# Finer-grained loading of x and q, and Vector-engine statistics rewritten as per-column tensor_scalar

A Trainium2 kernel in raw Bass, reviewed for correctness before it was run.

## The reference

~~~python
import numpy as np
import jax
import jax.numpy as jnp
def _softmax(x, axis=-1):
    return jax.nn.softmax(x, axis=axis)
def _gelu(x):
    return jax.nn.gelu(x, approximate=True)
def _silu(x):
    return jax.nn.silu(x)
def _sigmoid(x):
    return jax.nn.sigmoid(x)
def _layernorm(x, axis=-1, eps=1e-5):
    m = jnp.mean(x, axis=axis, keepdims=True)
    v = jnp.var(x, axis=axis, keepdims=True)
    return (x - m) / jnp.sqrt(v + eps)
def _scatter_add(tgt, idx, src, axis=0):
    return tgt.at[idx].add(src)
def _segment_sum(src, seg, n):
    return jax.ops.segment_sum(src, seg, n)
kernel_name = 'mk_conv_preact_d1_conv_nchw256_f8da57'
def setup_inputs(seed: int = 0):
    np.random.seed(seed)
    _w = jnp.asarray
    def _rec_inputs():
        import jax
        import jax.numpy as jnp
        _gk = jax.random.key(seed)
        x = 7.22e-05 + 1 * jax.random.normal(jax.random.fold_in(_gk, 1), (8, 256, 64, 64), jnp.float32)
        return x
    x = _rec_inputs()
    def _L0_conv_setup():
        import jax, jax.numpy as jnp
        import numpy as np
        H = 8
        DK = 64
        L = 64
        BN_EPS = 1e-05
        def calc_reindexing_tensor(l, Lr):
            x = jnp.arange(l)[:, None, None]
            i = jnp.arange(l)[None, :, None]
            r = jnp.arange(-(Lr - 1), Lr)[None, None, :]
            return ((i - x == r) & (jnp.abs(i - x) <= Lr)).astype(jnp.float32)
        key = jax.random.key(seed)
        ks = jax.random.split(key, 6)
        b, c, x, y = (8, 256, 64, 64)
        dim_hidden = H * DK
        return {'img': jax.random.normal(ks[0], (b, c, x, y), jnp.float32), 'w_qkv': jax.random.normal(ks[1], (dim_hidden * 3, c), jnp.float32) * 0.02, 'w_out': jax.random.normal(ks[2], (c, dim_hidden), jnp.float32) * 0.02, 'b_out': jnp.zeros((c,), jnp.float32), 'rel_rows': jax.random.normal(ks[3], (2 * L - 1, DK), jnp.float32), 'rel_columns': jax.random.normal(ks[4], (2 * L - 1, DK), jnp.float32), 'bn_gamma': jnp.ones((DK,), jnp.float32), 'bn_beta': jnp.zeros((DK,), jnp.float32)}
    _L0_conv_all = _L0_conv_setup()
    _L0_conv_in = {k: v for k, v in _L0_conv_all.items() if k in ('w_qkv', 'w_out', 'b_out', 'rel_rows', 'rel_columns', 'bn_gamma', 'bn_beta', )}
    del _L0_conv_all
    return {
        "x": x,
        "L0_conv_w_qkv": _L0_conv_in["w_qkv"],
        "L0_conv_w_out": _L0_conv_in["w_out"],
        "L0_conv_b_out": _L0_conv_in["b_out"],
        "L0_conv_rel_rows": _L0_conv_in["rel_rows"],
        "L0_conv_rel_columns": _L0_conv_in["rel_columns"],
        "L0_conv_bn_gamma": _L0_conv_in["bn_gamma"],
        "L0_conv_bn_beta": _L0_conv_in["bn_beta"],
    }
def reference(x, L0_conv_w_qkv, L0_conv_w_out, L0_conv_b_out, L0_conv_rel_rows, L0_conv_rel_columns, L0_conv_bn_gamma, L0_conv_bn_beta):
    import jax
    import jax.numpy as jnp
    def _L0_conv_ref(img, w_qkv, w_out, b_out, rel_rows, rel_columns, bn_gamma, bn_beta):
        import jax, jax.numpy as jnp
        import numpy as np
        H = 8
        DK = 64
        L = 64
        BN_EPS = 1e-05
        def calc_reindexing_tensor(l, Lr):
            x = jnp.arange(l)[:, None, None]
            i = jnp.arange(l)[None, :, None]
            r = jnp.arange(-(Lr - 1), Lr)[None, None, :]
            return ((i - x == r) & (jnp.abs(i - x) <= Lr)).astype(jnp.float32)
        b, c, x, y = img.shape
        m = x * y
        qkv = jnp.einsum('bcxy,oc->boxy', img, w_qkv)
        q, k, v = jnp.split(qkv, 3, axis=1)
        q = q.reshape(b * H, DK, m)
        k = k.reshape(b * H, DK, m)
        v = v.reshape(b * H, DK, m)
        k = jax.nn.softmax(k, axis=-1)
        context = jnp.einsum('ndm,nem->nde', k, v)
        content_out = jnp.einsum('nde,ndm->nem', context, q)
        content_out = content_out.reshape(b * H, DK, x, y)
        q4 = q.reshape(b * H, DK, x, y)
        v4 = v.reshape(b * H, DK, x, y)
        Ix = calc_reindexing_tensor(x, L)
        Px = jnp.einsum('xir,rd->xid', Ix, rel_rows)
        Sx = jnp.einsum('ndxy,xid->nixy', q4, Px)
        Yh = jnp.einsum('nixy,neiy->nexy', Sx, v4)
        mean = Yh.mean(axis=(0, 2, 3), keepdims=True)
        var = Yh.var(axis=(0, 2, 3), keepdims=True)
        Yh = (Yh - mean) * jax.lax.rsqrt(var + BN_EPS)
        Yh = Yh * bn_gamma[None, :, None, None] + bn_beta[None, :, None, None]
        Iy = Ix if x == y else calc_reindexing_tensor(y, L)
        Py = jnp.einsum('yir,rd->yid', Iy, rel_columns)
        Sy = jnp.einsum('ndxy,yid->nixy', q4, Py)
        rel_pos_out = jnp.einsum('nixy,nexi->nexy', Sy, Yh)
        out = content_out + rel_pos_out
        out = out.reshape(b, H * DK, x, y)
        return jnp.einsum('bcxy,oc->boxy', out, w_out) + b_out[None, :, None, None]
    def _gn(v, G=32, eps=1e-5):
        B_, C_, H_, W_ = v.shape
        g = v.reshape(B_, G, C_ // G, H_, W_)
        m = jnp.mean(g, axis=(2, 3, 4), keepdims=True)
        s = jnp.var(g, axis=(2, 3, 4), keepdims=True)
        return ((g - m) / jnp.sqrt(s + eps)).reshape(v.shape)
    def _ln_c(v, eps=1e-6):
        m = jnp.mean(v, axis=1, keepdims=True)
        s = jnp.var(v, axis=1, keepdims=True)
        return (v - m) / jnp.sqrt(s + eps)
    def _ln_t(v, eps=1e-5):
        m = jnp.mean(v, axis=-1, keepdims=True)
        s = jnp.var(v, axis=-1, keepdims=True)
        return (v - m) / jnp.sqrt(s + eps)
    def _to_tokens(v):
        B_, C_, H_, W_ = v.shape
        return v.reshape(B_, C_, H_ * W_).transpose(0, 2, 1)
    def _from_tokens(t, like):
        B_, C_, H_, W_ = like.shape
        return t.transpose(0, 2, 1).reshape(B_, C_, H_, W_)
    x = x + _L0_conv_ref(_gn(x), L0_conv_w_qkv, L0_conv_w_out, L0_conv_b_out, L0_conv_rel_rows, L0_conv_rel_columns, L0_conv_bn_gamma, L0_conv_bn_beta)
    return x
_drawn_inputs = setup_inputs
def setup_inputs(seed=0):
    import zlib
    import numpy as np
    out = dict(_drawn_inputs(seed))
    spreads = {'L0_conv_b_out': (0.0, 0.8), 'L0_conv_bn_gamma': (1.0, 0.2), 'L0_conv_bn_beta': (0.0, 0.1)}
    factors = {}
    for name, (base, spread) in spreads.items():
        noise = np.random.default_rng([zlib.crc32(name.encode()), seed]).standard_normal(out[name].shape)
        drawn = base * np.exp(spread * noise) if base else spread * noise
        out[name] = jnp.asarray(drawn.astype(out[name].dtype))
    for name, factor in factors.items():
        out[name] = (out[name] * factor).astype(out[name].dtype)
    return out
~~~

## The kernel before

This version passed the check below.

Parts that the change does not touch are left out, as marked.

~~~python
from contextlib import ExitStack
import concourse.bass as bass
from concourse import mybir
F32 = mybir.dt.float32
F16 = mybir.dt.float16
ALU = mybir.AluOpType
ACT = mybir.ActivationFunctionType
AX = mybir.AxisListType
P = 128
GN_EPS = 1e-5
BN_EPS = 1e-5
TINY = 1e-30
BANKS = 6
BANKS2 = 8
BANK = 512
YST = 4
YB = 2
XB = 2
def attention_kernel(nc, x, w_qkv_t, w_out_t, b_out, rel_rows_t, rel_cols_t, gamma, beta,
                     ident_in, group_in, parity_in, out):
    NB, C, H, W = x.shape
    CC = C // P
    DK = rel_rows_t.shape[0]
    HID = w_out_t.shape[0]
    HP = HID // P
    PIX = H * W
    HALF = W // 2
    NT = NB * HP
    NREL = 2 * W - 1
# ... lines 30 to 32 left out
    q_dram = nc.dram_tensor("q_scratch", (NT, 2, DK, 2, 2, H * HALF), F16, kind="Internal").ap()
    y_dram = nc.dram_tensor("y_scratch", (NT, 2, HALF, 2, DK, H), F32, kind="Internal").ap()
    c_dram = nc.dram_tensor("ctx_scratch", (NT, P, DK), F32, kind="Internal").ap()
    TERMS = ((0, 0), (0, 1), (1, 0))
    KV, Q, SX, YH = 16, 8, 8, 8
# ... lines 38 to 54 left out
    NF = len(loop_turn)
    SHIFT = len(first_turn) - NF
# ... lines 57 to 64 left out
    with ExitStack() as top:
        def sb(name, shape, dt, c=top):
            return c.enter_context(nc.sbuf_tensor(name, list(shape), dt))
        def ps(name, shape, c=top):
            return c.enter_context(nc.psum_tensor(name, list(shape), F32))
        def sem(name, c=top):
            return c.enter_context(nc.semaphore(name))
        bank = ps("bank", [P, BANKS2, BANK])
        CTX, SMALL = BANKS, BANKS + 1
# ... lines 74 to 103 left out
        with ExitStack() as st, nc.Block() as block:
# ... lines 105 to 115 left out
            s_const = sem("s_const", st)
            @block.sync
            def _(sp):
                sp.dma_start(w_f[:, :, :], w_qkv_t.rearrange("(a p) n -> p a n", p=P)).then_inc(s_ld, 16)
                sp.dma_start(wo_f[:, :, :], w_out_t.rearrange("(a p) n -> p a n", p=P)).then_inc(s_ld, 16)
                sp.dma_start(ident[:, :], ident_in[:, :]).then_inc(s_ld, 16)
                sp.dma_start(group[:, :], group_in[:, :]).then_inc(s_ld, 16)
                sp.dma_start(parity[:, :], parity_in[:, :]).then_inc(s_ld, 16)
                for g in range(2):
                    sp.dma_start(rel_in[g * 64:g * 64 + 64, 0, :], rel_rows_t[:, :]).then_inc(s_ld, 16)
                    sp.dma_start(rel_in[g * 64:g * 64 + 64, 1, :], rel_cols_t[:, :]).then_inc(s_ld, 16)
                for c in range(CC):
                    sp.dma_start(x_f[:, c, :], x_chunks[0, c]).then_inc(x_in, 16)
                for g in range(2):
                    half = slice(g * 64, g * 64 + 64)
                    sp.dma_start(gam[half, :], gamma.rearrange("(e o) -> e o", o=1),
                                 allow_slow_non_contiguous=True).then_inc(s_const, 16)
                    sp.dma_start(bet[half, :], beta.rearrange("(e o) -> e o", o=1),
                                 allow_slow_non_contiguous=True).then_inc(s_const, 16)
                sp.dma_start(bias[:, :], b_out.rearrange("(c p) -> p c", p=P),
                             allow_slow_non_contiguous=True).then_inc(s_const, 16)
                sp.wait_ge(s_ld, 144)
                sp.wait_ge(s_const, 80)
            @block.gpsimd
            def _(pool):
                pool.wait_ge(s_mx, 4)
                pool.partition_all_reduce(scale_all[:, :], mx[:, :], P, bass.bass_isa.ReduceOp.max).then_inc(s_all, 1)
                pool.memset(minus_half[:, :], -0.5).then_inc(s_all, 1)
            @block.vector
            def _(dve):
# ... lines 146 to 161 left out
                dve.wait_ge(s_all, 1)
                dve.tensor_scalar(scale_all[:, :], scale_all[:, :], TINY, None, ALU.max).then_inc(s_sc, 1)
                dve.wait_ge(s_sc, 1)
                dve.reciprocal(inv_all[:, :], scale_all[:, :]).then_inc(s_sc, 1)
                dve.tensor_tensor(factors[:, 1:2], scale_all[:, 0:1], scale_all[:, 0:1], ALU.mult).then_inc(s_sc, 1)
                dve.tensor_tensor(factors[:, 2:3], scale_all[:, 0:1], scale_all[:, 2:3], ALU.mult).then_inc(s_sc, 1)
                dve.wait_ge(s_sc, 4)
                dve.tensor_tensor(factors[:, 0:1], scale_all[:, 0:1], inv_all[:, 2:3], ALU.mult).then_inc(s_sc, 1)
                dve.tensor_tensor(factors[:, 1:2], factors[:, 1:2], scale_all[:, 1:2], ALU.mult).then_inc(s_sc, 1)
                dve.tensor_tensor(factors[:, 2:3], factors[:, 2:3], scale_all[:, 3:4], ALU.mult).then_inc(s_sc, 1)
                for k, (src, hi, lo) in enumerate(((w_f[:, :, :], w_hi[:, :, :], w_lo[:, :, :]),
                                                   (rr_f[:, :], rr_hi[:, :], rr_lo[:, :]))):
                    dve.wait_ge(s_hi, k + 1)
                    dve.scalar_tensor_tensor(lo, src, inv_all[:, k:k + 1], hi,
                                             ALU.mult, ALU.subtract).then_inc(s_sc, 1)
                dve.wait_ge(s_hi, 3)
                dve.scalar_tensor_tensor(rc_rest[0:64, 0:NREL], rel_in[0:64, 1, :], inv_all[0:64, 2:3],
                                         rc_both[0:64, 0:NREL], ALU.mult, ALU.subtract).then_inc(s_sc, 1)
                dve.wait_ge(s_sc, 10)
            @block.scalar
# ... lines 182 to 186 left out
        with p1, nc.Block() as block:
# ... lines 188 to 192 left out
            VW = P + 2
# ... lines 194 to 242 left out
            NXC = 4
            XC = PIX // NXC
            XR = H // NXC
            NBN = 16 + 1 + 2 + 2 + 1 + 4 + 2
# ... lines 247 to 260 left out
            TURN_MAX, COLUMN_MAX, SPREAD_MAX, COPY_MAX = 4, 5, 7, 8
            SHIFT_AT = {9: 0, 11: 1, 13: 2, 15: 3}
            EXP_AT = {11: 0, 13: 1, 15: 2, 17: 3}
            P_HI_AT = {13: 0, 15: 1, 17: 2, 19: 3}
            P_LO_AT = {17: 0, 19: 1, 21: 2, 23: 3}
            def x_piece(c, j):
                return x_f[:, c, j * XC:j * XC + XC].rearrange("p (x g y) -> p g x y", g=2, y=HALF)
            def turns(eng, turn):
                turn(0, first_turn)
                for b in range(1, NB - 1):
                    turn(b, loop_turn)
                turn(NB - 1, final_turn)
            xh_kv = [t[:, :, :, :, :].rearrange("p c g x y -> p c y (g x)") for t in (x_hi, x_lo)]
            w_kv = [t[:, :, HID:3 * HID].rearrange("p c (t n) -> p c t n", t=2) for t in (w_hi, w_lo)]
            @block.sync
            def _(sp):
                def load_x(index):
                    for c in range(CC):
                        sp.dma_start(x_f[:, c, :], x_chunks[index, c]).then_inc(x_in, 16)
                sp.sem_inc(q_st, 128)
                sp.sem_inc(ctx_st, 16)
                for s in range(YST):
                    sp.sem_inc(y_st[s], 16)
                def store_y(b, hp, i):
                    sp.wait_ge(freed, evacuated(b, ("yh", hp, i)))
                    k, g = i // 2, i % 2
                    sp.dma_start(y_dram[b * HP + hp, g, 8 * k:8 * k + 8].rearrange("y h e x -> (h e) y x"),
                                 yst[:, i % YST, :, :]).then_inc(y_st[i % YST], 16)
                def store_context(t):
                    sp.wait_ge(ctx_out, t * 3 + 4)
                    sp.dma_start(c_dram[t], cst[:, :]).then_inc(ctx_st, 16)
                def turn(b, order):
                    if order is not final_turn:
                        sp.wait_ge(x_lo_done, (b + 1) * (CC * NXC))
                        load_x(b + 1)
                    else:
                        sp.wait_ge(x_lo_done, NB * (CC * NXC))
                        for k in range(YST):
                            sp.wait_ge(y_st[k], 16 * (1 + 2 * YH // YST))
                        load_y(sp, 0, 0)
                        load_y(sp, 0, 1)
                    for hp in range(HP):
                        before = order is not first_turn or hp > 0
                        def store_q(h2):
                            sp.wait_ge(freed, evacuated(b, ("q", hp, Q - 1 if hp == HP - 1 else 4 * h2 + 3)))
                            for part, src in enumerate((q_hi, q_lo)):
                                for g in range(2):
                                    sp.dma_start(q_dram[b * HP + hp].rearrange("l d h g n -> l g h d n")[part, g, h2],
                                                 src[g * 64:g * 64 + 64, h2, :, :, :].rearrange("p a y x -> p (a y x)")
                                                 ).then_inc(q_st, 16)
                        def store_ys(*which):
                            for i in which:
                                if before:
                                    store_y(b, hp - 1, i)
                        store_ys(0, 1)
                        if hp < HP - 1:
                            store_q(0)
                        store_ys(2, 3)
                        if before:
                            store_context(b * HP + (hp - 1))
                        store_ys(4, 5)
                        if hp == HP - 1:
                            store_q(0)
                        store_q(1)
                        store_ys(6, 7)
                    if order is final_turn:
                        for i in range(YH):
                            store_y(b, HP - 1, i)
                        store_context(b * HP + (HP - 1))
                turns(sp, turn)
                sp.wait_ge(q_st, 128 * (NT + 1))
                sp.wait_ge(ctx_st, 16 * (NT + 1))
                for s in range(YST):
                    sp.wait_ge(y_st[s], 16 * (NT * YH // YST + 1))
                sp.wait_ge(x_in, 16 * CC * NB)
            @block.tensor
            def _(pe):
                def pairs(outs, lhs, rhs, first, last, **kw):
                    for n, (a, m) in enumerate(TERMS):
                        mm = pe.matmul(outs, lhs[a], rhs[m], start=first and n == 0,
                                       stop=last and n == 2, **kw)
                    return mm
                def gn_groups(nth):
                    pe.wait_ge(bn_done, nth * NBN + 21)
                    pe.matmul(gn_ps[:, 0:4], group[:, :], mv[:, :, :].rearrange("p c k -> p (c k)"),
                              start=True, stop=True).then_inc(gn_sum, 1)
                pe.sem_inc(ctx_done, 1)
# ... lines 348 to 361 left out
                def turn(b, order):
                    for n, (kind, hp, i) in enumerate(order):
                        N = at(b, (kind, hp, i))
# ... lines 365 to 418 left out
                        for h, j in chain(order, n):
# ... lines 420 to 423 left out
                            if j == TURN_MAX:
                                if order is first_turn and h == 0:
                                    pe.wait_ge(bn_done, 22)
                                if h == 3 and order is not final_turn:
                                    pe.wait_ge(bn_done, (b + 1) * NBN + 22)
                                pe.wait_ge(kmax_done, t * 3 + 3)
                                pe.transpose(small_ps[:, 0:P], kmax[:, :], ident[:, :]).then_inc(small, 1)
# ... lines 431 to 441 left out
            def _(act):
                def split_x(nth, piece):
                    act.wait_ge(x_norm, nth * 8 + piece * CC + 1)
                    act.activation(x_hi[:, 0, :, piece * XR:piece * XR + XR, :], x_piece(0, piece),
                                   ACT.Copy).then_inc(x_hi_a, 1)
# ... lines 447 to 493 left out
            def context_out(dve, t):
# ... lines 495 to 498 left out
                for g in range(2):
                    s = slice(g * 64, g * 64 + 64)
                    dve.tensor_scalar(cst[s, :], ctx_ps[s, g * 64:g * 64 + 64], cden[s, 0:1], factors[s, 0:1],
                                      ALU.mult, ALU.mult).then_inc(ctx_out, 1)
            @block.vector
            def _(dve):
                dve.memset(v_hi[:, 0, :, P:VW], 1.0).then_inc(init, 1)
                dve.memset(v_hi[:, 1, :, P:VW], 1.0).then_inc(init, 1)
                dve.memset(v_lo[:, 0, :, P:VW], 0.0).then_inc(init, 1)
                dve.memset(v_lo[:, 1, :, P:VW], 0.0).then_inc(init, 1)
                dve.sem_inc(freed, BANKS)
                dve.sem_inc(ctx_out, 1)
                def image_stats(b, hp):
                    n = (b if hp > 0 else b - 1) * 4
                    dve.wait_ge(freed, evacuated(b, ("yh", hp, YH - 1)))
                    dve.memset(spare[:, 0:2], 0.0).then_inc(y_stats, 1)
                    dve.bn_aggr(ymv[:, :], ybn[:, :, :, :].rearrange("p h i s -> p (h i s)")).then_inc(y_stats, 1)
                    dve.wait_ge(y_stats, n + 2)
                    dve.scalar_tensor_tensor(ymv[:, 1:2], ymv[:, 0:1], ymv[:, 0:1], ymv[:, 1:2],
                                             ALU.mult, ALU.add).then_inc(y_stats, 1)
                    dve.wait_ge(y_stats, n + 3)
                    dve.tensor_tensor(acc[:, :], acc[:, :], ymv[:, :], ALU.add).then_inc(y_stats, 1)
                def gn_stats(nth, k):
                    c, j = k // 8, k % 8
                    if k % 8 == 0:
                        dve.wait_ge(x_in, nth * 16 * CC + 16 * CC)
                    dve.bn_stats(bn6[:, c, j, :], x_f[:, c, j * 512:j * 512 + 512]).then_inc(bn_done, 1)
                def gn_channels(nth):
                    base = nth * NBN
                    dve.wait_ge(bn_done, base + 16)
                    dve.memset(spare[:, 0:2], 0.0).then_inc(bn_done, 1)
                    for c in range(CC):
                        dve.bn_aggr(mv[:, c, :], bn6[:, c, :, :].rearrange("p a b -> p (a b)")).then_inc(bn_done, 1)
                    dve.wait_ge(bn_done, base + 19)
                    for c in range(CC):
                        dve.scalar_tensor_tensor(mv[:, c, 1:2], mv[:, c, 0:1], mv[:, c, 0:1], mv[:, c, 1:2],
                                                 ALU.mult, ALU.add).then_inc(bn_done, 1)
                def gn_scale(nth):
                    base = nth * NBN + 21
                    dve.wait_ge(gn_sum, nth + 1)
                    dve.tensor_copy(gs[:, :, :].rearrange("p c k -> p (c k)"), gn_ps[:, 0:4]).then_inc(bn_done, 1)
                    dve.wait_ge(bn_done, base + 1)
                    dve.tensor_tensor(rstd[:, :], gs[:, :, 0], gs[:, :, 0], ALU.mult).then_inc(bn_done, 1)
                    dve.wait_ge(bn_done, base + 2)
                    dve.tensor_tensor(rstd[:, :], gs[:, :, 1], rstd[:, :], ALU.subtract).then_inc(bn_done, 1)
                    dve.wait_ge(bn_done, base + 3)
                    dve.tensor_scalar(rstd[:, :], rstd[:, :], 0.0, None, ALU.max).then_inc(bn_done, 1)
                    dve.wait_ge(bn_done, base + 4)
                    dve.tensor_scalar(rstd[:, :], rstd[:, :], GN_EPS, None, ALU.add).then_inc(bn_done, 1)
                def gn_bias(nth):
                    base = nth * NBN + 21
                    dve.wait_ge(gn_root, nth + 1)
                    dve.tensor_tensor(nbias[:, :], gs[:, :, 0], rstd[:, :], ALU.mult).then_inc(bn_done, 1)
                    dve.wait_ge(bn_done, base + 6)
                    dve.tensor_scalar(nbias[:, :], nbias[:, :], -1.0, None, ALU.mult).then_inc(bn_done, 1)
                def gn_apply(nth, k):
                    c, j = k % CC, k // CC
                    if k == 0:
                        dve.wait_ge(bn_done, nth * NBN + NBN)
                    s = x_f[:, c, j * XC:j * XC + XC]
                    dve.tensor_scalar(s, s, rstd[:, c:c + 1], nbias[:, c:c + 1],
                                      ALU.mult, ALU.add).then_inc(x_norm, 1)
                def split_x(nth, j):
                    s = slice(j * XR, j * XR + XR)
                    dve.wait_ge(x_norm, nth * 8 + (CC * j + 2))
                    dve.tensor_copy(x_hi[:, 1, :, s, :], x_piece(1, j)).then_inc(x_hi_b, 1)
                    dve.wait_ge(x_hi_a, nth * NXC + (j + 1))
                    dve.tensor_tensor(x_lo[:, 0, :, s, :], x_piece(0, j), x_hi[:, 0, :, s, :],
                                      ALU.subtract).then_inc(x_lo_done, 1)
                for k in range(16):
                    gn_stats(0, k)
# ... lines 570 to 576 left out
                def turn(b, order):
                    for n, (kind, hp, i) in enumerate(order):
# ... lines 579 to 581 left out
                        if kind == "kv":
                            v = src.rearrange("p (j t n) -> p j t n", j=2, t=2)
                            dve.tensor_tensor(v_lo[:, hp % 2, 2 * i:2 * i + 2, 0:P], v[:, :, 1, :],
                                              v_hi[:, hp % 2, 2 * i:2 * i + 2, 0:P], ALU.subtract).then_inc(freed, 1)
                            if i % 8 == 7:
                                j = i // 8
# ... lines 588 to 592 left out
                                dve.tensor_tensor(m, k_f[:, hp % 2, 16 * j:16 * j + 8, :], k_f[:, hp % 2, 16 * j + 8:16 * j + 16, :],
                                                  ALU.max).then_inc(kmax_step, 1)
                                dve.wait_ge(kmax_step, t * 6 + j * 3 + 1)
                                dve.tensor_tensor(m[:, 0:4, :], m[:, 0:4, :], m[:, 4:8, :], ALU.max).then_inc(kmax_step, 1)
                                dve.wait_ge(kmax_step, t * 6 + j * 3 + 2)
                                dve.tensor_tensor(m[:, 0:2, :], m[:, 0:2, :], m[:, 2:4, :], ALU.max).then_inc(kmax_step, 1)
                                dve.wait_ge(kmax_step, t * 6 + j * 3 + 3)
                                dve.tensor_tensor(kmax[:, :] if j == 0 else m[:, 0, :], m[:, 0, :], m[:, 1, :],
                                                  ALU.max).then_inc(kmax_done, 1)
                            if i == KV - 1:
                                dve.wait_ge(kmax_done, t * 3 + 2)
                                dve.tensor_tensor(kmax[:, :], kmax[:, :], k_max[:, 0, :], ALU.max).then_inc(kmax_done, 1)
                            if hp in (1, 2) and i >= 8 and order is not final_turn:
                                gn_stats(b + 1, (hp - 1) * 8 + (i - 8))
# ... lines 607 to 610 left out
                        elif kind == "q":
                            x0, h2 = q_item(hp, i)
                            own = slice(x0 // XB, (x0 + 16) // XB)
                            dve.tensor_tensor(q_lo[:, h2, own, :, :], src.rearrange("p (a x y) -> p a y x", x=XB, y=HALF),
                                              q_hi[:, h2, own, :, :], ALU.subtract).then_inc(freed, 1)
                        elif kind == "sx":
                            s = slice(8 * i, 8 * i + 8)
                            dve.tensor_tensor(sx_lo[:, :, s], src.rearrange("p (x h) -> p h x", x=8), sx_hi[:, :, s],
                                              ALU.subtract).then_inc(freed, 1)
                        else:
                            if i == 0 and hp % HP == 0 and not (order is first_turn):
                                dve.wait_ge(y_stats, b * 4)
                            dve.bn_stats(ybn[:, hp % HP, i, :], src).then_inc(freed, 1)
                            if hp % HP == HP - 1 and i == YH - 1:
                                image_stats(b, hp)
                        for h, j in chain(order, n):
                            th = b * HP + h
                            if j == COLUMN_MAX:
# ... lines 629 to 632 left out
                                dve.tensor_scalar(diag, ident[:, :], colmax[:, 0:1], None,
                                                  ALU.mult).then_inc(max_done, 1)
                            if j == COPY_MAX:
                                dve.wait_ge(small, th * 2 + 2)
# ... lines 637 to 650 left out
            def _(pool):
                def split_x(nth, j):
                    pool.wait_ge(x_hi_b, nth * NXC + (j + 1))
                    s = slice(j * XR, j * XR + XR)
                    pool.tensor_tensor(x_lo[:, 1, :, s, :], x_piece(1, j), x_hi[:, 1, :, s, :],
                                       ALU.subtract).then_inc(x_lo_done, 1)
                def gn_power(nth):
                    pool.wait_ge(bn_done, nth * NBN + 26)
                    pool.tensor_tensor(rstd[:, :], rstd[:, :], minus_half[:, 0:CC], ALU.pow).then_inc(gn_root, 1)
                gn_power(0)
                for j in range(NXC):
                    split_x(0, j)
                def shift(t, slot, j):
# ... lines 664 to 666 left out
                    pool.tensor_tensor(kk, kk, negmax[:, :].unsqueeze(1).to_broadcast([P, 8, P]),
                                       ALU.add).then_inc(shifted, 1)
                def split_p(t, slot, j):
                    pool.wait_ge(p_hi_done, t * 4 + (j + 1))
                    s = slice(8 * j, 8 * j + 8)
                    pool.tensor_tensor(p_lo[:, s, :], k_f[:, slot, s, :], p_hi[:, s, :],
                                       ALU.subtract).then_inc((p_lo_a, p_lo_b)[j // 2], 1)
                def turn(b, order):
                    for n, (kind, hp, i) in enumerate(order):
# ... lines 676 to 685 left out
        SY, RO, PR = 8, 8, CC * 8
        SY_BEFORE = (0, 2, 5, 8)
# ... lines 688 to 724 left out
        YC = 4
        XY = H // YC
        XA = XY // YB
        XS = 8
        DVE_NORM = (3,)
        FIRST_SPLITS = {("sy", 5): (0,), ("sy", 7): (1,), ("ro", 1): (2, 3)}
        with ExitStack() as p2, nc.Block() as block:
# ... lines 732 to 762 left out
            c_in = sem("c_in", p2)
            x_in = [sem(f"xr_in{s}", p2) for s in range(XS)]
            y_norm = sem("y_norm", p2)
            y_norm_b = sem("y_norm_b", p2)
            yb_hi_done = sem("yb_hi_done", p2)
            yb_lo_done = sem("yb_lo_done", p2)
            cb_hi_done = sem("cb_hi_done", p2)
            cb_lo_done = sem("cb_lo_done", p2)
            out_st = [sem(f"out_st{s}", p2) for s in range(XS)]
            w_split = sem("w_split", p2)
            @block.sync
            def _(sp):
                def load_q(b, hp, c):
                    x0 = c * XY
                    for part in range(2):
                        rows = slice(part * 64, part * 64 + 64)
                        sp.dma_start(q2[rows, hp % 2, :, :, x0 // XB:(x0 + XY) // XB, :, :].rearrange("p h g a y x -> p (h g) (a y x)"),
                                     q_dram[b * HP + hp].rearrange("l d h g n -> l d (h g) n")
                                     [part, :, :, x0 * HALF:(x0 + XY) * HALF]).then_inc(q_in[hp % 2], 16)
                def load_context(b, hp):
                    for part in range(2):
                        sp.dma_start(c_f[part * 64:part * 64 + 64, :, :],
                                     c_dram[b * HP + hp].rearrange("(h d) e -> d h e", h=2)).then_inc(c_in, 16)
                def load_residual(b, image, u):
                    m, nn = u % CC, u // CC
                    sp.wait_ge(out_st[u % XS], b * (PR // XS * 16) + (image * (PR // XS) + u // XS + 1) * 16)
                    sp.dma_start(x_res[:, u % XS, :], x_chunks[b + image, m][:, nn * BANK:(nn + 1) * BANK]
                                 ).then_inc(x_in[u % XS], 16)
                for s in range(XS):
                    sp.sem_inc(out_st[s], 16)
                for c in range(YC):
                    load_q(0, 0, c)
                load_context(0, 0)
                for c in range(YC):
                    load_q(0, 1, c)
                sp.wait_ge(cb_lo_done, 1)
                load_context(0, 1)
                sp.dma_start(wo_f, w_out_t.rearrange("(a p) n -> p a n", p=P)).then_inc(w_in, 16)
                sp.wait_ge(yb_lo_done, YC)
                load_y(sp, 0, 2, range(2))
                def turn(b, order):
                    for hp in range(HP):
                        more = order is not final_turn2 or hp + 2 < HP
                        for i in range(RO):
                            if i % 2 == 1:
                                sp.wait_ge(filled, at2(b, ("ro", hp, i)) + 1)
                            if i % 2 == 1 and more:
                                load_q(b, hp + 2, i // 2)
                                if i < 7:
                                    load_y(sp, b, hp + 2, range(i + 1, i + 3))
                            if i == RO - 1 and (order is not final_turn2 or hp + 3 < HP):
                                sp.wait_ge(yb_lo_done, (b * HP + (hp + 2)) * YC)
                                load_y(sp, b, hp + 3, range(2))
                            if i == 1 and more:
                                sp.wait_ge(cb_lo_done, b * HP + (hp + 2))
                                load_context(b, hp + 2)
                            if hp == HP - 2 and i % 2 == 1:
                                if order is first_turn2 and i == 1:
                                    sp.wait_ge(w_split, 3)
                                for u in range(i - 1, i + 1):
# ... lines 823 to 833 left out
                for s in range(XS):
                    sp.wait_ge(out_st[s], 16 * (NB * PR // XS + 1))
            @block.tensor
            def _(pe):
# ... lines 838 to 840 left out
                pe.wait_ge(stat, 9)
                pe.matmul(small_ps[:, P:2 * P], ones[:, :], st[:, :, :].rearrange("p s e -> p (s e)"),
                          start=True, stop=True).then_inc(stat_ps, 1)
                def turn(b, order):
                    for n, (kind, hp, i) in enumerate(order):
                        t = b * HP + hp
                        r = bank_of2(order, n)
                        pe.wait_ge(freed, at2(b, (kind, hp, i)) + 1)
                        if order is first_turn2 and r == SMALL and n < BANKS2:
                            pe.wait_ge(stat, 10)
                        if kind == "sy":
                            if i == 0:
                                pe.wait_ge(q_in[hp % 2], (b * 2 + (hp // 2 + 1)) * (32 * YC))
                            for j in range(8):
                                y = 8 * i + j
                                for k, table in enumerate((rc_both, rc_rest)):
                                    for h in range(2):
                                        mm = pe.matmul(bank[h * 64:h * 64 + 64, r, j * 64:j * 64 + 64],
                                                       table[:, W - 1 - y:W - 1 - y + 64],
                                                       q2[:, hp % 2, h, y // HALF, :, y % HALF, :],
                                                       start=k == 0, stop=k == 1)
                        elif kind == "ro":
                            if i == 0:
                                pe.wait_ge(cb_lo_done, t + 1)
                                pe.wait_ge(freed, evacuated2(b, ("sy", hp, SY - 1)))
                            if i % 2 == 1:
                                continue
                            pe.wait_ge(yb_lo_done, t * YC + (i // 2 + 1))
                            pe.wait_ge(freed, at2(b, (kind, hp, i)) + 2)
                            banks = (r, (r + 1) % BANKS2)
# ... lines 871 to 896 left out
                        else:
# ... lines 898 to 902 left out
                            if hp == -1 and m == 0:
                                pe.wait_ge(freed, b * NF2 + (SHIFT2 + loop_turn2.index(("ro", HP - 1, nn)) - NF2 + BANKS2 + 1))
                            for h in range(HP):
                                for k, (a, mo) in enumerate(TERMS):
# ... lines 907 to 912 left out
            def _(act):
# ... lines 914 to 916 left out
                def split_piece(t, hp, c):
                    if isinstance(t, int) and t == 0 and c in DVE_NORM:
                        act.wait_ge(y_norm_b, 2 * (c - DVE_NORM[0]) + 2)
                    else:
                        act.wait_ge(y_norm, t * (2 * YC) + (2 * c + 2))
                    act.activation(yb_hi[:, c * XA:(c + 1) * XA, :, :],
                                   y_f[:, hp % 2, :, c * XY:(c + 1) * XY].rearrange("p e (a x) -> p a e x", x=YB),
# ... lines 924 to 930 left out
                LATER = 3
                def turn(b, order):
                    for n, (kind, hp, i) in enumerate(order):
                        t = b * HP + hp
                        src = bank[:, bank_of2(order, n), :]
                        if kind == "pr":
                            act.wait_ge(x_in[i % XS], b * (PR // XS * 16) + (hp * (PR // XS) + i // XS + 1) * 16)
                            act.activation(x_res[:, i % XS, :], x_res[:, i % XS, :], ACT.Identity,
                                           bias=bias[:, i % CC:i % CC + 1]).then_inc(hi_done, 1)
# ... lines 940 to 963 left out
            def _(dve):
                dve.memset(cb_rest[64:128, :, :, :], 0.0).then_inc(init, 1)
                dve.sem_inc(freed, BANKS2)
                dve.wait_ge(stat_ps, 1)
                dve.tensor_scalar(ev[:, :], small_ps[:, 0:2], 0.5 / NB, None, ALU.mult).then_inc(stat, 1)
                dve.wait_ge(stat, 1)
                dve.scalar_tensor_tensor(var[:, :], ev[:, 0:1], ev[:, 0:1], ev[:, 1:2],
                                         ALU.mult, ALU.subtract).then_inc(stat, 1)
                dve.wait_ge(stat, 2)
                dve.tensor_scalar(var[:, :], var[:, :], factors[:, 1:2], factors[:, 1:2],
                                  ALU.mult, ALU.mult).then_inc(stat, 1)
                dve.wait_ge(stat, 3)
                dve.tensor_scalar(var[:, :], var[:, :], -1.0, 0.0, ALU.mult, ALU.max).then_inc(stat, 1)
                dve.wait_ge(stat, 4)
                dve.tensor_scalar(var[:, :], var[:, :], BN_EPS, None, ALU.add).then_inc(stat, 1)
                dve.wait_ge(root, 1)
                dve.scalar_tensor_tensor(mul[:, :], var[:, :], factors[:, 1:2], gam[:, :],
                                         ALU.mult, ALU.mult).then_inc(stat, 1)
                dve.wait_ge(stat, 6)
                dve.scalar_tensor_tensor(nadd[:, :], ev[:, 0:1], mul[:, 0:1], bet[:, :],
                                         ALU.mult, ALU.subtract).then_inc(stat, 1)
                dve.tensor_scalar(st[:, 0, :], fold[:, 0, :], mul[:, 0:1], None, ALU.mult).then_inc(stat, 1)
                dve.wait_ge(stat, 7)
                dve.tensor_scalar(st[:, 1, :], fold[:, 0, :], nadd[:, 0:1], -1.0, ALU.mult, ALU.mult).then_inc(stat, 1)
                dve.wait_ge(stat_ps, 2)
                dve.tensor_scalar(y_norm_by[:, :, :].rearrange("p s e -> p (s e)"), small_ps[:, P:2 * P], 0.5, None,
                                  ALU.mult).then_inc(stat, 1)
                def split_context(t, hp):
                    dve.wait_ge(cb_hi_done, t + 1)
                    dve.tensor_tensor(cb_rest[0:64, hp % 2, :, :], c_f[0:64, :, :], cb_both[0:64, hp % 2, :, :],
                                      ALU.subtract).then_inc(cb_lo_done, 1)
                def normalise_first(c):
                    yy = y_f[:, 0, :, c * XY:(c + 1) * XY]
                    dve.wait_ge(stat, 10)
                    dve.wait_ge(y_in[0], 128)
                    dve.tensor_tensor(yy, yy, y_mul[:, :].unsqueeze(2).to_broadcast([P, DK, XY]),
                                      ALU.mult).then_inc(y_norm_b, 1)
                    dve.wait_ge(y_norm_b, 2 * (c - DVE_NORM[0]) + 1)
                    dve.tensor_tensor(yy, yy, y_add[:, :].unsqueeze(2).to_broadcast([P, DK, XY]),
# ... lines 1003 to 1071 left out
def kernel(x, L0_conv_w_qkv, L0_conv_w_out, L0_conv_b_out, L0_conv_rel_rows, L0_conv_rel_columns,
# ... lines 1073 to 1090 left out
    args = [nc.dram_tensor(n, a.shape, mybir.dt.from_np(a.dtype), kind="ExternalInput").ap()
            for n, a in arrays.items()]
    out = nc.dram_tensor("out", arrays["x"].shape, F32, kind="ExternalOutput").ap()
# ... lines 1094 to 1097 left out
~~~

## The change

The change cuts the loads of x into quarter-channel pieces and spreads the next image's pieces between the q, y and context stores, so that they no longer block the sync queue at the start of a turn. Group-norm statistics on channel chunk 0 can then start once that chunk has landed. In the second pass q is reloaded by head and half image, which makes longer contiguous runs. Small two-tensor Vector operations become `tensor_scalar` with per-partition scalar operands, and two steps of the variance and the bias are fused.

~~~diff
--- before.py
+++ after.py
@@ -124,9 +124,11 @@
                 for g in range(2):
                     sp.dma_start(rel_in[g * 64:g * 64 + 64, 0, :], rel_rows_t[:, :]).then_inc(s_ld, 16)
                     sp.dma_start(rel_in[g * 64:g * 64 + 64, 1, :], rel_cols_t[:, :]).then_inc(s_ld, 16)
                 for c in range(CC):
-                    sp.dma_start(x_f[:, c, :], x_chunks[0, c]).then_inc(x_in, 16)
+                    for k in range(4):
+                        s = slice(k * (PIX // 4), (k + 1) * (PIX // 4))
+                        sp.dma_start(x_f[:, c, s], x_chunks[0, c][:, s]).then_inc(x_in, 16)
                 for g in range(2):
                     half = slice(g * 64, g * 64 + 64)
                     sp.dma_start(gam[half, :], gamma.rearrange("(e o) -> e o", o=1),
                                  allow_slow_non_contiguous=True).then_inc(s_const, 16)
@@ -273,11 +275,11 @@
             xh_kv = [t[:, :, :, :, :].rearrange("p c g x y -> p c y (g x)") for t in (x_hi, x_lo)]
             w_kv = [t[:, :, HID:3 * HID].rearrange("p c (t n) -> p c t n", t=2) for t in (w_hi, w_lo)]
             @block.sync
             def _(sp):
-                def load_x(index):
-                    for c in range(CC):
-                        sp.dma_start(x_f[:, c, :], x_chunks[index, c]).then_inc(x_in, 16)
+                def load_x(index, c, quarter):
+                    s = slice(quarter * XC, quarter * XC + XC)
+                    sp.dma_start(x_f[:, c, s], x_chunks[index, c][:, s]).then_inc(x_in, 16)
                 sp.sem_inc(q_st, 128)
                 sp.sem_inc(ctx_st, 16)
                 for s in range(YST):
                     sp.sem_inc(y_st[s], 16)
@@ -291,9 +293,9 @@
                     sp.dma_start(c_dram[t], cst[:, :]).then_inc(ctx_st, 16)
                 def turn(b, order):
                     if order is not final_turn:
                         sp.wait_ge(x_lo_done, (b + 1) * (CC * NXC))
-                        load_x(b + 1)
+                        load_x(b + 1, 0, 0)
                     else:
                         sp.wait_ge(x_lo_done, NB * (CC * NXC))
                         for k in range(YST):
                             sp.wait_ge(y_st[k], 16 * (1 + 2 * YH // YST))
@@ -311,19 +313,26 @@
                         def store_ys(*which):
                             for i in which:
                                 if before:
                                     store_y(b, hp - 1, i)
+                        def next_x(quarter):
+                            if order is not final_turn and hp < CC and (hp, quarter) != (0, 0):
+                                load_x(b + 1, hp, quarter)
+                        next_x(0)
                         store_ys(0, 1)
                         if hp < HP - 1:
                             store_q(0)
+                        next_x(1)
                         store_ys(2, 3)
                         if before:
                             store_context(b * HP + (hp - 1))
+                        next_x(2)
                         store_ys(4, 5)
                         if hp == HP - 1:
                             store_q(0)
                         store_q(1)
                         store_ys(6, 7)
+                        next_x(3)
                     if order is final_turn:
                         for i in range(YH):
                             store_y(b, HP - 1, i)
                         store_context(b * HP + (HP - 1))
@@ -331,9 +340,9 @@
                 sp.wait_ge(q_st, 128 * (NT + 1))
                 sp.wait_ge(ctx_st, 16 * (NT + 1))
                 for s in range(YST):
                     sp.wait_ge(y_st[s], 16 * (NT * YH // YST + 1))
-                sp.wait_ge(x_in, 16 * CC * NB)
+                sp.wait_ge(x_in, 64 * CC * NB)
             @block.tensor
             def _(pe):
                 def pairs(outs, lhs, rhs, first, last, **kw):
                     for n, (a, m) in enumerate(TERMS):
@@ -513,16 +522,18 @@
                     dve.wait_ge(freed, evacuated(b, ("yh", hp, YH - 1)))
                     dve.memset(spare[:, 0:2], 0.0).then_inc(y_stats, 1)
                     dve.bn_aggr(ymv[:, :], ybn[:, :, :, :].rearrange("p h i s -> p (h i s)")).then_inc(y_stats, 1)
                     dve.wait_ge(y_stats, n + 2)
-                    dve.scalar_tensor_tensor(ymv[:, 1:2], ymv[:, 0:1], ymv[:, 0:1], ymv[:, 1:2],
-                                             ALU.mult, ALU.add).then_inc(y_stats, 1)
+                    dve.tensor_scalar(ymv[:, 1:2], ymv[:, 0:1], ymv[:, 0:1], ymv[:, 1:2],
+                                      ALU.mult, ALU.add).then_inc(y_stats, 1)
                     dve.wait_ge(y_stats, n + 3)
-                    dve.tensor_tensor(acc[:, :], acc[:, :], ymv[:, :], ALU.add).then_inc(y_stats, 1)
+                    for k in range(2):
+                        o = dve.tensor_scalar(acc[:, k:k + 1], acc[:, k:k + 1], ymv[:, k:k + 1], None, ALU.add)
+                    o.then_inc(y_stats, 1)
                 def gn_stats(nth, k):
                     c, j = k // 8, k % 8
                     if k % 8 == 0:
-                        dve.wait_ge(x_in, nth * 16 * CC + 16 * CC)
+                        dve.wait_ge(x_in, nth * 64 * CC + 64 * (c + 1))
                     dve.bn_stats(bn6[:, c, j, :], x_f[:, c, j * 512:j * 512 + 512]).then_inc(bn_done, 1)
                 def gn_channels(nth):
                     base = nth * NBN
                     dve.wait_ge(bn_done, base + 16)
@@ -530,28 +541,28 @@
                     for c in range(CC):
                         dve.bn_aggr(mv[:, c, :], bn6[:, c, :, :].rearrange("p a b -> p (a b)")).then_inc(bn_done, 1)
                     dve.wait_ge(bn_done, base + 19)
                     for c in range(CC):
-                        dve.scalar_tensor_tensor(mv[:, c, 1:2], mv[:, c, 0:1], mv[:, c, 0:1], mv[:, c, 1:2],
-                                                 ALU.mult, ALU.add).then_inc(bn_done, 1)
+                        dve.tensor_scalar(mv[:, c, 1:2], mv[:, c, 0:1], mv[:, c, 0:1], mv[:, c, 1:2],
+                                          ALU.mult, ALU.add).then_inc(bn_done, 1)
                 def gn_scale(nth):
                     base = nth * NBN + 21
                     dve.wait_ge(gn_sum, nth + 1)
                     dve.tensor_copy(gs[:, :, :].rearrange("p c k -> p (c k)"), gn_ps[:, 0:4]).then_inc(bn_done, 1)
                     dve.wait_ge(bn_done, base + 1)
-                    dve.tensor_tensor(rstd[:, :], gs[:, :, 0], gs[:, :, 0], ALU.mult).then_inc(bn_done, 1)
-                    dve.wait_ge(bn_done, base + 2)
-                    dve.tensor_tensor(rstd[:, :], gs[:, :, 1], rstd[:, :], ALU.subtract).then_inc(bn_done, 1)
+                    for c in range(CC):
+                        dve.tensor_scalar(rstd[:, c:c + 1], gs[:, c, 0:1], gs[:, c, 0:1], gs[:, c, 1:2],
+                                          ALU.mult, ALU.subtract).then_inc(bn_done, 1)
                     dve.wait_ge(bn_done, base + 3)
-                    dve.tensor_scalar(rstd[:, :], rstd[:, :], 0.0, None, ALU.max).then_inc(bn_done, 1)
+                    dve.tensor_scalar(rstd[:, :], rstd[:, :], -1.0, 0.0, ALU.mult, ALU.max).then_inc(bn_done, 1)
                     dve.wait_ge(bn_done, base + 4)
                     dve.tensor_scalar(rstd[:, :], rstd[:, :], GN_EPS, None, ALU.add).then_inc(bn_done, 1)
                 def gn_bias(nth):
                     base = nth * NBN + 21
                     dve.wait_ge(gn_root, nth + 1)
-                    dve.tensor_tensor(nbias[:, :], gs[:, :, 0], rstd[:, :], ALU.mult).then_inc(bn_done, 1)
-                    dve.wait_ge(bn_done, base + 6)
-                    dve.tensor_scalar(nbias[:, :], nbias[:, :], -1.0, None, ALU.mult).then_inc(bn_done, 1)
+                    for c in range(CC):
+                        dve.tensor_scalar(nbias[:, c:c + 1], gs[:, c, 0:1], rstd[:, c:c + 1], -1.0,
+                                          ALU.mult, ALU.mult).then_inc(bn_done, 1)
                 def gn_apply(nth, k):
                     c, j = k % CC, k // CC
                     if k == 0:
                         dve.wait_ge(bn_done, nth * NBN + NBN)
@@ -771,15 +782,15 @@
             out_st = [sem(f"out_st{s}", p2) for s in range(XS)]
             w_split = sem("w_split", p2)
             @block.sync
             def _(sp):
-                def load_q(b, hp, c):
-                    x0 = c * XY
+                def load_q(b, hp, part_of_x, h):
+                    a = H // XB // 2
                     for part in range(2):
                         rows = slice(part * 64, part * 64 + 64)
-                        sp.dma_start(q2[rows, hp % 2, :, :, x0 // XB:(x0 + XY) // XB, :, :].rearrange("p h g a y x -> p (h g) (a y x)"),
-                                     q_dram[b * HP + hp].rearrange("l d h g n -> l d (h g) n")
-                                     [part, :, :, x0 * HALF:(x0 + XY) * HALF]).then_inc(q_in[hp % 2], 16)
+                        sp.dma_start(q2[rows, hp % 2, h, :, part_of_x * a:(part_of_x + 1) * a, :, :].rearrange("p g a y x -> p g (a y x)"),
+                                     q_dram[b * HP + hp, part, :, h, :, part_of_x * (PIX // 4):(part_of_x + 1) * (PIX // 4)]
+                                     ).then_inc(q_in[hp % 2], 16)
                 def load_context(b, hp):
                     for part in range(2):
                         sp.dma_start(c_f[part * 64:part * 64 + 64, :, :],
                                      c_dram[b * HP + hp].rearrange("(h d) e -> d h e", h=2)).then_inc(c_in, 16)
@@ -789,13 +800,13 @@
                     sp.dma_start(x_res[:, u % XS, :], x_chunks[b + image, m][:, nn * BANK:(nn + 1) * BANK]
                                  ).then_inc(x_in[u % XS], 16)
                 for s in range(XS):
                     sp.sem_inc(out_st[s], 16)
-                for c in range(YC):
-                    load_q(0, 0, c)
+                for k in range(4):
+                    load_q(0, 0, k // 2, k % 2)
                 load_context(0, 0)
-                for c in range(YC):
-                    load_q(0, 1, c)
+                for k in range(4):
+                    load_q(0, 1, k // 2, k % 2)
                 sp.wait_ge(cb_lo_done, 1)
                 load_context(0, 1)
                 sp.dma_start(wo_f, w_out_t.rearrange("(a p) n -> p a n", p=P)).then_inc(w_in, 16)
                 sp.wait_ge(yb_lo_done, YC)
@@ -806,9 +817,13 @@
                         for i in range(RO):
                             if i % 2 == 1:
                                 sp.wait_ge(filled, at2(b, ("ro", hp, i)) + 1)
                             if i % 2 == 1 and more:
-                                load_q(b, hp + 2, i // 2)
+                                if i in (3, 5):
+                                    load_q(b, hp + 2, 0, i // 2 - 1)
+                                if i == 7:
+                                    for h in range(2):
+                                        load_q(b, hp + 2, 1, h)
                                 if i < 7:
                                     load_y(sp, b, hp + 2, range(i + 1, i + 3))
                             if i == RO - 1 and (order is not final_turn2 or hp + 3 < HP):
                                 sp.wait_ge(yb_lo_done, (b * HP + (hp + 2)) * YC)
@@ -849,9 +864,9 @@
                         if order is first_turn2 and r == SMALL and n < BANKS2:
                             pe.wait_ge(stat, 10)
                         if kind == "sy":
                             if i == 0:
-                                pe.wait_ge(q_in[hp % 2], (b * 2 + (hp // 2 + 1)) * (32 * YC))
+                                pe.wait_ge(q_in[hp % 2], (b * 2 + (hp // 2 + 1)) * 128)
                             for j in range(8):
                                 y = 8 * i + j
                                 for k, table in enumerate((rc_both, rc_rest)):
                                     for h in range(2):
~~~

## The check

The check is the build for the chip, then a run in the instruction-level simulator with its race detector on. The run must end, and the outputs must be finite and agree with the reference within bounds. The ways it can end:

A. it passes
B. a data race: two accesses to the same memory (SBUF, PSUM or DRAM) that nothing orders, a PSUM bank conflict among them
C. a semaphore race: a wait that different increments can meet, or an increment or clear that is not ordered with a wait and can change what the wait sees
D. deadlock or hang: instructions wait on each other for ever, whether the build finds the cycle, the simulator stops, or the run times out
E. NaN or inf turns up in an output or on the way
F. wrong values: finite, but they differ from the reference by more than the check allows
G. a read of memory that was never written or still holds another tile's data, or an access out of bounds
H. the build refuses the kernel: no space, an operand or instruction that the hardware rules do not allow, or a check of the builder such as low-precision accumulation
I. the chip stops the program with an error

## The review, before the run

**x_in (least trusted).** SP is the only producer and DVE's `gn_stats` is the visible consumer.

- Totals agree. The setup adds 2×4×16 = 128. Each of the seven later images adds one direct `load_x(b + 1, 0, 0)` plus seven `next_x` calls, again 128. The sum is 1024 = `64 * CC * NB`.
- The intermediate wait is the problem. Before, both chunks waited for the whole image, `nth * 16 * CC + 16 * CC`. Now chunk 0 waits for `nth * 64 * CC + 64 * (c + 1)`, which is 64 of 128 for image 0.
- In setup all eight DMAs are issued back to back on this one semaphore. SP then waits only for `s_ld` and `s_const`, never for `x_in`. When `gn_stats(0, 0)` waits for 64, chunk 1's four DMAs have been issued on the same semaphore too.
- The Trainium skill's page "DMA: Bandwidth & Descriptors" says that completion is not FIFO per issuing engine, and that two in-flight DMAs on one semaphore can fill each other's count. So where a load of chunk 1 can be in flight beside chunk 0's, a count of 64 may be three quarters of chunk 0 plus one of chunk 1, or a mix of partial counts. `bn_stats` would then read `x_f[:, 0, ...]` while it is still being written.
- The loop has the same fault in a smaller form. `next_x(3)` ends hp 0 and `next_x(0)` opens hp 1 with no SP wait between them. Chunk 0's last quarter and chunk 1's first can be in flight together, while DVE at `kv` hp 1, i = 8 waits for `(b+1)*128 + 64`.
- The rest of the kernel avoids this pattern. `y_st[s]`, `out_st[s]` and the second pass's `x_in[s]` are per slot, `q_in` is per parity, and `s_const` is kept apart from `s_ld`. A cure is one semaphore per chunk, or the old whole-image load and wait.

**Order on SP against DVE.** Chunk 0's last quarter now sits behind `store_q(1)` and `store_ys(6, 7)` of hp 0. DVE blocks for it at `kv` hp 1, i = 8. This is safe if q(hp) and yh(hp-1) precede kv(hp+1, 8) in the turn order. The store order suggests they do, but the list is not shown, so a small deadlock risk stays.

**x_f reuse.** The first piece waits for `x_lo_done >= (b+1)*8`, which covers both splits of the previous image. Later pieces follow on SP. Safe.

**bn_done.** `gn_scale` still makes five increments: one copy, two per-column, one negate and max, one epsilon. They reach base+5 = 26, as `gn_power` expects. The wait for base+3 covers both column results. `gn_bias` makes two, giving 28 = NBN. Safe.

**y_stats and acc.** There are still four increments per image. The first `acc` column has no increment, but a later DVE instruction carries one and the engine is FIFO. The next image's waits include that count. Safe under in-order completion.

**Numerics.** mean² − E[x²], then × −1 and max 0, gives the clamped variance. The bias is mean·rstd·(−1). Pointer scalars of one dtype, and a pointer with an immediate, are already used in the second pass. The aliased `ymv[:, 1:2]` was aliased before too.

**q reload.** `a = 16` blocks × 32 columns × XB 2 = 1024 = `PIX // 4`, matching the DRAM slice. The h and g axes match the old load. Four calls × 2 DMAs × 16 = 128 per hp, equal to the PE wait. Half 0 is overwritten only after `filled` for ro 3 (rows 0–31), and half 1 only after ro 7. A parity has one load set in flight at a time. Safe.

**Build.** Indexing and rearranges are legal: `(a y x)` is contiguous in a block range, and partitions stay in dim 0.

If the detector treated DMAs of one queue as completing in order, the kernel would pass. The per-slot semaphores argue against that.

Chances: A 0.21, B 0.08, C 0.61, D 0.05, E 0.01, F 0.01, G 0.01, H 0.01, I 0.01.

Forecast: C.

## The result

The version failed with a semaphore race.

~~~text
SemaphoreRace: DVE (I-44323) waits for semaphore $102 x_in >= 192, which can be met by SP (I-146) (incremented it to 144), SP (I-152) (incremented it to 160), SP (I-153) (incremented it to 176), SP (I-159) (incremented it to 192) and also by SP (I-152) (incremented it to 160), SP (I-153) (incremented it to 176), SP (I-159) (incremented it to 192), SP (I-160) (incremented it to 208): on hardware the wait may pass after either.
~~~

## The repair

A later version passed the same check. Against the failing version:

~~~diff
--- before.py
+++ after.py
@@ -94,19 +94,19 @@
         x_f = sb("x_f", [P, CC, PIX], F32)
         y_in = [sem(f"y_in{k}") for k in range(2)]
         p1 = ExitStack()
         w_hi = sb("w_hi", [P, CC, 3 * HID], F16, p1)
         w_lo = sb("w_lo", [P, CC, 3 * HID], F16, p1)
         rr_hi = sb("rr_hi", [P, 2 * P], F16, p1)
         rr_lo = sb("rr_lo", [P, 2 * P], F16, p1)
         ident = sb("ident", [P, P], F32, p1)
         group = sb("group", [P, P], F32, p1)
-        x_in = sem("x_in", p1)
+        x_in = [sem(f"x_in{c}", p1) for c in range(CC)]
         with ExitStack() as st, nc.Block() as block:
             w_f = sb("w_f", [P, CC, 3 * HID], F32, st)
             rr_f = sb("rr_f", [P, 2 * P], F32, st)
             wo_f = sb("wo_f", [P, HP, C], F32, st)
             mx = sb("mx", [P, 4], F32, st)
             rel_in = sb("rel_in", [P, 2, NREL], F32, st)
             s_zero = sem("s_zero", st)
             s_ld = sem("s_ld", st)
             s_mx = sem("s_mx", st)
@@ -121,19 +121,19 @@
                 sp.dma_start(ident[:, :], ident_in[:, :]).then_inc(s_ld, 16)
                 sp.dma_start(group[:, :], group_in[:, :]).then_inc(s_ld, 16)
                 sp.dma_start(parity[:, :], parity_in[:, :]).then_inc(s_ld, 16)
                 for g in range(2):
                     sp.dma_start(rel_in[g * 64:g * 64 + 64, 0, :], rel_rows_t[:, :]).then_inc(s_ld, 16)
                     sp.dma_start(rel_in[g * 64:g * 64 + 64, 1, :], rel_cols_t[:, :]).then_inc(s_ld, 16)
                 for c in range(CC):
                     for k in range(4):
                         s = slice(k * (PIX // 4), (k + 1) * (PIX // 4))
-                        sp.dma_start(x_f[:, c, s], x_chunks[0, c][:, s]).then_inc(x_in, 16)
+                        sp.dma_start(x_f[:, c, s], x_chunks[0, c][:, s]).then_inc(x_in[c], 16)
                 for g in range(2):
                     half = slice(g * 64, g * 64 + 64)
                     sp.dma_start(gam[half, :], gamma.rearrange("(e o) -> e o", o=1),
                                  allow_slow_non_contiguous=True).then_inc(s_const, 16)
                     sp.dma_start(bet[half, :], beta.rearrange("(e o) -> e o", o=1),
                                  allow_slow_non_contiguous=True).then_inc(s_const, 16)
                 sp.dma_start(bias[:, :], b_out.rearrange("(c p) -> p c", p=P),
                              allow_slow_non_contiguous=True).then_inc(s_const, 16)
                 sp.wait_ge(s_ld, 144)
@@ -272,19 +272,19 @@
                 for b in range(1, NB - 1):
                     turn(b, loop_turn)
                 turn(NB - 1, final_turn)
             xh_kv = [t[:, :, :, :, :].rearrange("p c g x y -> p c y (g x)") for t in (x_hi, x_lo)]
             w_kv = [t[:, :, HID:3 * HID].rearrange("p c (t n) -> p c t n", t=2) for t in (w_hi, w_lo)]
             @block.sync
             def _(sp):
                 def load_x(index, c, quarter):
                     s = slice(quarter * XC, quarter * XC + XC)
-                    sp.dma_start(x_f[:, c, s], x_chunks[index, c][:, s]).then_inc(x_in, 16)
+                    sp.dma_start(x_f[:, c, s], x_chunks[index, c][:, s]).then_inc(x_in[c], 16)
                 sp.sem_inc(q_st, 128)
                 sp.sem_inc(ctx_st, 16)
                 for s in range(YST):
                     sp.sem_inc(y_st[s], 16)
                 def store_y(b, hp, i):
                     sp.wait_ge(freed, evacuated(b, ("yh", hp, i)))
                     k, g = i // 2, i % 2
                     sp.dma_start(y_dram[b * HP + hp, g, 8 * k:8 * k + 8].rearrange("y h e x -> (h e) y x"),
                                  yst[:, i % YST, :, :]).then_inc(y_st[i % YST], 16)
@@ -335,19 +335,20 @@
                     if order is final_turn:
                         for i in range(YH):
                             store_y(b, HP - 1, i)
                         store_context(b * HP + (HP - 1))
                 turns(sp, turn)
                 sp.wait_ge(q_st, 128 * (NT + 1))
                 sp.wait_ge(ctx_st, 16 * (NT + 1))
                 for s in range(YST):
                     sp.wait_ge(y_st[s], 16 * (NT * YH // YST + 1))
-                sp.wait_ge(x_in, 64 * CC * NB)
+                for c in range(CC):
+                    sp.wait_ge(x_in[c], 64 * NB)
             @block.tensor
             def _(pe):
                 def pairs(outs, lhs, rhs, first, last, **kw):
                     for n, (a, m) in enumerate(TERMS):
                         mm = pe.matmul(outs, lhs[a], rhs[m], start=first and n == 0,
                                        stop=last and n == 2, **kw)
                     return mm
                 def gn_groups(nth):
                     pe.wait_ge(bn_done, nth * NBN + 21)
@@ -526,19 +527,19 @@
                     dve.tensor_scalar(ymv[:, 1:2], ymv[:, 0:1], ymv[:, 0:1], ymv[:, 1:2],
                                       ALU.mult, ALU.add).then_inc(y_stats, 1)
                     dve.wait_ge(y_stats, n + 3)
                     for k in range(2):
                         o = dve.tensor_scalar(acc[:, k:k + 1], acc[:, k:k + 1], ymv[:, k:k + 1], None, ALU.add)
                     o.then_inc(y_stats, 1)
                 def gn_stats(nth, k):
                     c, j = k // 8, k % 8
                     if k % 8 == 0:
-                        dve.wait_ge(x_in, nth * 64 * CC + 64 * (c + 1))
+                        dve.wait_ge(x_in[c], nth * 64 + 64)
                     dve.bn_stats(bn6[:, c, j, :], x_f[:, c, j * 512:j * 512 + 512]).then_inc(bn_done, 1)
                 def gn_channels(nth):
                     base = nth * NBN
                     dve.wait_ge(bn_done, base + 16)
                     dve.memset(spare[:, 0:2], 0.0).then_inc(bn_done, 1)
                     for c in range(CC):
                         dve.bn_aggr(mv[:, c, :], bn6[:, c, :, :].rearrange("p a b -> p (a b)")).then_inc(bn_done, 1)
                     dve.wait_ge(bn_done, base + 19)
                     for c in range(CC):
~~~

## Why

**The fault.** All loads of x into `x_f` raise one semaphore, `x_in`. The change asks `gn_stats` to stop at a count in the middle of an image:

`dve.wait_ge(x_in, nth * 64 * CC + 64 * (c + 1))`

With CC = 2, a threshold of 192 arises only for nth = 1, c = 0, since image 0 stops at 128. That is `gn_stats(b + 1, (hp - 1) * 8 + (i - 8))` with b = 0, hp = 1, i = 8. The wait is meant to say that the four quarters of chunk 0 of image 1 have landed. The count had reached 128 with image 0.

**SP in the first turn.** At hp = 0 `before` is false, so no y or context stores are issued. SP's instructions then run as follows:

- `load_x(b + 1, 0, 0)` raises `x_in` to 144. This is I-146.
- `store_q(0)` is one wait and four DMAs.
- `next_x(1)` and `next_x(2)` stand next to each other, to 160 and 176. These are I-152 and I-153.
- `store_q(1)` is again one wait and four DMAs.
- `next_x(3)` is to 192. This is I-159.
- `next_x(0)` of hp = 1 is chunk 1's first quarter, to 208. This is I-160.

The numbers in the message fit this count exactly. The waits on SP between these pieces are on `freed`, which counts work on image 0; none is on `x_in`, so none shows that an earlier piece has landed. Any four of the five loads add 64 to 128. The intended set is I-146, I-152, I-153 and I-159. The message also gives I-152, I-153, I-159 and I-160, where chunk 0's first quarter is missing and chunk 1's first quarter fills its place.

The version before had no such place. Its wait was for the whole image, which is every increment that could be outstanding.

**The repair.** It makes `x_in` a list with one semaphore per chunk. The setup loads and `load_x` raise `x_in[c]`, and the wait becomes `dve.wait_ge(x_in[c], nth * 64 + 64)`. The threshold is now the sum of all loads issued on that semaphore so far.

Chunk 1 can no longer contribute to chunk 0's count. The next image's loads cannot either. SP issues them only after `sp.wait_ge(x_lo_done, (b + 1) * (CC * NXC))`. That count needs the splits of the current image, which follow normalisation and hence this wait. The four quarters may land in any order, because all four are needed. This is a cure: the wait now proves what the read needs.

The final wait on SP is only adapted to the list. Every line of the repair belongs to this fault. The `tensor_scalar` rewrites, the new order of x pieces among the stores and the q reload stayed as they were and passed, so none of them needed a repair.

**Not settled.** The setup has the same shape: eight loads back to back on one `x_in`, then a wait for 64. The tool named the wait for 192 and not that one. Why the checker did not object to the setup wait is not worked out here. The repair changes both.

## On a chip

It could do harm on a chip: DMAs need not complete in issue order, and the skill page "DMA: Bandwidth & Descriptors" reports stale reads when two loads in flight share a semaphore. By the code, `bn_stats` would then read part of `x_f[:, 0, ...]` that still holds the previous image's values, normalised in place, and give wrong but finite group statistics. Whether it would happen with this kernel's timing was not run.

## The review in hindsight

The review was right in letter and cause. The deciding step was to compare the new intermediate wait with everything that raises `x_in` and to ask which other loads could be in flight. It found the place the tool named: "`next_x(3)` ends hp 0 and `next_x(0)` opens hp 1 with no SP wait between them", with the wait at hp 1, i = 8. The cure it offered first, one semaphore per chunk, is the one that passed.

The account of the loop is incomplete. The review led with the setup wait for 64 and called the loop "the same fault in a smaller form", naming only chunk 0's last quarter and chunk 1's first. The tool reported the loop, and its alternative leaves out I-146, the first quarter. SP's waits between the pieces are on `freed`, which counts work on image 0, so no earlier quarter is known to have landed. All five loads belong to the ambiguity.

The deadlock doubt about the later pieces was left open for lack of the turn order. The repaired version keeps that order and passed.

## What to carry to other kernels

When a load is cut into pieces and a consumer is allowed to start early, check whether its wait still covers every increment that can be outstanding on that semaphore. Give each separately awaited piece its own semaphore, and check that the next use's loads are held back until the wait has passed. A wait on another semaphore between the issues shows nothing about the landing of the data when that semaphore is raised only by compute work that has not waited, itself or through other engines, for that data or for a later DMA of the same queue, as `freed` is here between these five loads.
